# A change to a kernel

A Trainium2 kernel in raw Bass. Each change is traced through the code before it is run; then its result is given, and at the end why.

## The inputs

The reference program's inputs, by name, type and shape:

~~~text
L0_attn_x: float32 [4, 1024, 128]
L0_attn_log_A_diag: float32 [128, 16]
L0_attn_B_w: float32 [16, 128]
L0_attn_C_w: float32 [128, 16]
L0_attn_D_vec: float32 [128]
L0_ffn_ln1_w: float32 [128]
L0_ffn_ln1_b: float32 [128]
L0_ffn_ln2_w: float32 [128]
L0_ffn_ln2_b: float32 [128]
L0_ffn_conv_w: float32 [128, 1, 3]
L0_ffn_attn_w: float32 [128, 384]
L0_ffn_proj_w: float32 [128, 128]
L0_ffn_router_w: float32 [128, 4]
L0_ffn_expert_wv: float32 [4, 128, 1024]
L0_ffn_expert_proj: float32 [4, 512, 128]
~~~

## The kernel

This version passes the check below. Parts that the changes do not touch are left out, as marked.

~~~python
from contextlib import ExitStack
import numpy as np
import concourse.bass as bass
from concourse import mybir
F32 = mybir.dt.float32
BF16 = mybir.dt.bfloat16
U32 = mybir.dt.uint32
ALU = mybir.AluOpType
ACT = mybir.ActivationFunctionType
AX_X = mybir.AxisListType.X
P = 128
NB = 4
T = 1024
D = 128
S = 16
CH = 8
# ... lines 17 to 20 left out
KT = T // P
NE = 4
DFF = 512
FT = DFF // P
EPS = 1e-5
# ... lines 26 to 32 stand in the diff
HIGH = 0xFFFFF000
RATE_MAX = 1e4
SCALE = float(1.0 / np.sqrt(np.float32(HD)))
VC = 9
VW = 32
C_IDENT, C_HALF, C_MASKQ, C_MASKK = 0, P, 3 * P, 5 * P
C_COS = 7 * P
C_SIN = C_COS + T
C_DS = C_SIN + T
# ... lines 42 to 45 left out
C_ONE = C_CM + CH
# ... lines 47 to 49 left out
C_ER = C_TI + TILES
C_P = C_ER + NE
C_ID = C_P + 1
C_IDZ = C_ID + NB * CH
C_ALL = C_IDZ + 2 * NE
def constants():
# ... lines 56 to 64 left out
    freq = np.arange(T, dtype=np.float32)[None, :] * inv[:, None]
    d = n % 16 // 2
    c[:, C_COS:C_COS + T] = np.cos(freq)[d % (HD // 2)]
    c[:, C_SIN:C_SIN + T] = np.sin(freq)[d % (HD // 2)] * np.where(d < HD // 2, -1, 1)[:, None]
# ... lines 69 to 78 left out
    c[:, C_TI:C_TI + TILES] = np.arange(TILES)
    c[:, C_ER:C_ER + NE] = REGION * np.arange(NE) - 1
    c[:, C_P] = n
    c[:, C_ID:C_ID + NB * CH] = (np.arange(NB)[None, :, None] * T + CH * n[:, None, None]
                                 + np.arange(CH)[None, None, :]).reshape(P, NB * CH)
    c[:, C_IDZ:C_IDZ + 2 * NE] = NB * T + n[:, None] + P * np.arange(2 * NE)[None, :]
    return c
class Chain:
    def __init__(self, eng, sem):
        self.eng, self.sem, self.base, self.n = eng, sem, 0, 0
# ... lines 89 to 91 left out
    def sync(self):
        self.eng.wait_ge(self.sem, self.base + self.n)
    def link(self, ins):
        self.done(ins)
        self.sync()
# ... lines 97 to 104 left out
def exp_units():
    out = []
    for half in range(2):
        for j in range(4 * (half + 1)):
# ... lines 109 to 114 left out
EXPU = exp_units()
# ... lines 116 to 122 left out
def layer_kernel(nc, const, x, log_a, b_w, c_w, d_vec, ln1_w, ln1_b, ln2_w, ln2_b, conv_w,
                 attn_w, proj_w, router_w, expert_wv, expert_proj, out):
    ctx = ExitStack()
    with ctx:
        def sb(name, shape, dt=F32):
            return ctx.enter_context(nc.sbuf_tensor(name, shape, dt))
        def sem(name):
            return ctx.enter_context(nc.semaphore(name))
        cst = sb("cst", [P, C_COS])
        small = sb("small", [P, C_ALL - C_DS])
        def con(at, n):
            return small[:, at - C_DS:at - C_DS + n]
# ... lines 135 to 144 left out
        x1 = sb("x1", [P, NB, CH, D])
        v_all = sb("v_all", [P, NB, KT, NH, VC])
        o_all = sb("o_all", [P, NB, KT, D])
        eps_t = sb("eps_t", [P, 1])
        zero2 = sb("zero2", [2, T])
        region = nc.sbuf_base + 64 - nc.sbuf_base % 64
        class Region:
            def __init__(self):
                self.at = region
            def __call__(self, name, shape, dt=F32):
# ... lines 155 to 157 left out
                assert self.at <= nc.sbuf_usable_end, (name, self.at)
# ... lines 159 to 170 left out
        ra.at = max(ra.at, region + 8 * 4 * T * 2)
        hz = [ra(f"hz{u}", [P, CH, D]) for u in range(2)]
        cos = ra("cos", [P, T])
        sin = ra("sin", [P, T])
        hT = [ra(f"hT{u}", [P, T + 2]) for u in range(2)]
        hc = [ra(f"hc{u}", [P, T]) for u in range(2)]
        tq = [ra(f"tq{k}", [P, T]) for k in range(2)]
        tr = [ra(f"tr{k}", [P, T]) for k in range(2)]
        part = [[ra(f"part{k}_{j}", [P, T]) for j in range(2)] for k in range(2)]
# ... lines 180 to 198 left out
        rb = Region()
        qs, ks = [], []
        for g in range(HG):
            qs.append(rb(f"qs{g}", [P, 2, T], F32R))
            ks.append(rb(f"ks{g}", [P, 2, T], F32R))
        vs = [rb(f"vs{g}", [P, KT, 4, VW]) for g in range(2)]
        pT = [rb(f"pT{n}", [P, T]) for n in range(4)]
        oT = [rb(f"oT{n}", [P, 512]) for n in range(2)]
        mx = [rb(f"mx{n}", [P, 2, 2, KT]) for n in range(2)]
        mxb = [rb(f"mxb{n}", [P, 2, 2, 4]) for n in range(2)]
# ... lines 209 to 220 stand in the diff
        scc = [rc(f"scc{u}", [P, 2, CH]) for u in range(2)]
        lmax = rc("lmax", [P, CH])
        pick = rc("pick", [P, CH, NE])
        left = rc("left", [P, CH])
        rowc = rc("rowc", [P, NE])
        incl = rc("incl", [P, CH, NE])
        offs = rc("offs", [P, NE])
        last_row = rc("last_row", [P, NE])
        rank = rc("rank", [P, CH])
        count = rc("count", [P, NE])
        zero8 = rc("zero8", [P, CH])
# ... lines 232 to 238 stand in the diff
        jump_e = rc("jump_e", [P, NE])
        past = rc("past", [P, TILES, NE])
        past_j = rc("past_j", [P, TILES, NE])
# ... lines 242 to 265 stand in the diff
        s_set_act = sem("setup_act")
        s_set_dve = sem("setup_dve")
        s_set_pool = sem("setup_pool")
        s_set_pe = sem("setup_pe")
        s_x = [sem(f"x_loaded{u}") for u in range(2)]
# ... lines 271 to 310 left out
        s_oc = sem("half_copied")
        s_ot = sem("half_transposed")
        s_on = sem("half_normalised")
        s_otr = sem("o_transposed")
        s_oca = sem("o_turned")
# ... lines 316 to 323 stand in the diff
        s_lg = sem("logits_ready")
# ... lines 325 to 332 stand in the diff
        s_zrow = sem("zeros_ready")
        s_ysc = sem("expert_out_released")
        s_id = sem("token_numbers_kept")
        s_aT = sem("activations_transposed")
        s_aTc = sem("activations_turned")
        s_zero = sem("spare_rows_cleared")
# ... lines 339 to 361 stand in the diff
        MROW = 16 * 2
        HALF0 = sum(1 for e in EXPU if e[0] == 0)
        HEAD = 13
        TAILU = NEU - HEAD
        LAST = NEU + TAILU
        MAXIMA, OUT_0, OUT_1 = "maxima", "out 0", "out 1"
        RING = []
# ... lines 369 to 371 left out
        assert len(RING) % 3 == 0
# ... lines 373 to 376 left out
        AT_P = (2, 12, 23, 33)
# ... lines 378 to 382 left out
        def tile_turn(k, slot):
            if isinstance(k, int):
                return 16 * (k // 4 + 1)
            return 4 * (k - slot) + 16
        def stage(eng, b, g, first=False):
            q_g = q_parts[b].rearrange("g r j d s t -> g r (j d) (s t)")
            k_g = k_parts[b].rearrange("g r j d s t -> g r j d (s t)")
            for r in range(2):
# ... lines 391 to 397 left out
                if not first:
                    eng.dma_start(qs[g][64 * r + KR:64 * r + KM, :, :].bitcast(F32),
                                  zero2[:, :].unsqueeze(1).broadcast_to([2, 2, T])).then_inc(s_stage[g], 16)
        @block.sync
        def _(sp):
# ... lines 403 to 412 left out
            for dst, src in (
                (w_qkv[:, :], attn_w), (cos[:, :], const[:, C_COS:C_COS + T]),
                (sin[:, :], const[:, C_SIN:C_SIN + T]),
# ... lines 416 to 426 left out
            with sp.Fori(0, 2) as i:
# ... lines 428 to 442 left out
            stage(sp, 0, 1, first=True)
            sp.wait_ge(s_clear, 3)
            stage(sp, 0, 2, first=True)
            max_rows(0, 0)
            sp.wait_ge(s_clear, 4)
            stage(sp, 0, 3, first=True)
            def load_experts(two):
                for e in two:
                    sp.dma_start(w_exp[:, e, 0:2 * DFF], expert_wv[e]).then_inc(s_experts, 16)
                    sp.dma_start(w_exp[:, e, 2 * DFF:WE].rearrange("p (f d) -> p f d", d=D),
# ... lines 453 to 464 left out
            with sp.Fori(1, NB - 1) as b:
# ... lines 466 to 477 left out
            sp.dma_start(h_sorted[NE * REGION:ROWS, :].rearrange("(e p) d -> p e d", p=P),
                         zrow[:, NE:2 * NE, :]).then_inc(s_zero, 16)
            sp.wait_ge(s_plan, 1)
            for e in range(NE):
                row = sp.value_load(tail[0:1, e:e + 1], min_val=0, max_val=ROWS - P)
                sp.dma_start(h_sorted[bass.ds(row, P), :], zrow[:, e, :]).then_inc(s_tail, 16)
            rows = [sp.value_load(tile_row[0:1, k:k + 1], min_val=0, max_val=ROWS - P) for k in range(4)]
            sp.wait_ge(s_zero, 16)
            sp.wait_ge(s_tail, 16 * NE)
            for u in range(2):
                sp.wait_ge(s_scat[u], 16 * 2 * CH)
            for k in range(4):
                sp.dma_start(h_row[k][:, :], h_sorted[bass.ds(rows[k], P), :]).then_inc(s_hrow[k], 16)
# ... lines 491 to 496 stand in the diff
                for j in range(4):
# ... lines 498 to 517 stand in the diff
            def tp(out_, in_, k=P):
                return nc.tensor.transpose(out_, in_, ident[0:k, 0:k])
            pe.sem_inc(s_mr, MR_CREDIT)
            pe.sem_inc(s_ex, EX_CREDIT)
            for u in range(2):
                pe.sem_inc(s_vc[u], VC_CREDIT)
                pe.sem_inc(s_rope[u], ROPE_CREDIT)
            pe.sem_inc(s_oc, OC_CREDIT)
# ... lines 526 to 533 left out
            with pe.Fori(0, 2) as i:
# ... lines 535 to 603 left out
            def take_bank(n, what):
                at, m = RING.index(what) - 3, n
                while True:
# ... lines 607 to 610 left out
                    before = RING[at]
                    if isinstance(before, int):
                        pe.wait_ge(s_mr, NMU * m + before + 1 + MR_CREDIT)
# ... lines 614 to 617 left out
                    if before in (OUT_0, OUT_1) and not (isinstance(m, int) and m < 2):
                        pe.wait_ge(s_on, 2 * (m - 2) + (1 if before == OUT_0 else 2))
# ... lines 620 to 648 left out
            def exp_unit(n, g, idx):
                half, j, q0, nq, heads = EXPU[idx]
# ... lines 651 to 668 left out
            def weigh(n, par, idx):
                half, j, q0, nq, heads = EXPU[idx]
# ... lines 671 to 675 left out
                if j == 0:
                    pe.wait_ge(s_oc, 2 * n + half + OC_CREDIT)
# ... lines 678 to 686 left out
            def turn_max(n, par, bank):
                pe.wait_ge(s_mg, n + 1)
                pe.sem_inc(s_mgr, 1)
                tp(ps[0:64, bank, 0:P], mxs[par][:, :, :, :, :].rearrange("p r j s t -> p (r j s t)")).then_inc(s_mt, 1)
            def turn_out(n, half, bank=5):
                pe.wait_ge(s_oc, 2 * n + half + 1 + OC_CREDIT)
# ... lines 693 to 707 left out
            def turn_o(b):
# ... lines 709 to 713 left out
                elif b < NB - 1:
                    pe.wait_ge(s_x2, b)
# ... lines 716 to 804 left out
            def turn_tile(k, s4):
                pe.wait_ge(s_hrow[s4], tile_turn(k, s4))
                if not isinstance(k, int) or k > 0:
                    pe.wait_ge(s_hTt, k)
                tp(ps[:, HBANK, 0:P], h_row[s4][:, 0:D]).then_inc(s_tT, 1)
# ... lines 810 to 824 left out
            def down(k, s2, first=False):
                e = expert(k)
                pe.wait_ge(s_aTc, k + 1)
                if not first:
                    pe.wait_ge(s_yr, k)
# ... lines 830 to 850 left out
            turn_activations(TILES - 2, 0)
            down(TILES - 3, 1)
            turn_activations(TILES - 1, 1)
            down(TILES - 2, 0)
            down(TILES - 1, 1)
        @block.scalar
        def _(act):
            A = nc.scalar.activation
            for u in range(2):
                act.sem_inc(s_stored[u], STORED_CREDIT)
            act.sem_inc(s_pv, PV_CREDIT)
            for g in range(HG):
                act.sem_inc(s_stage[g], STAGE_CREDIT)
            act.sem_inc(s_ot, OT_CREDIT)
            act.wait_ge(s_params, 16 * 8)
            A(lg_d[:, :], lg_d[:, :], ACT.Exp)
            A(lg_g[:, :], lg_g[:, :], ACT.Exp).then_inc(s_set_act, 1)
            act.wait_ge(s_set_dve, 2)
            A(pu[:, :], aT[:, :], ACT.Exp, scale=small[:, C_PU - C_DS:C_PU - C_DS + 1])
            for r in range(CH):
                at = C_PI - C_DS + r
                A(pi[:, r, :], aT[:, :], ACT.Exp, scale=small[:, at:at + 1])
                last = A(ph[:, r, :], aG[:, :], ACT.Exp, scale=-float(r + 1))
# ... lines 874 to 876 left out
            for i in range(2):
                for u in range(2):
                    act.wait_ge(s_xtr[u], i + 1)
                    A(xT[u][:, 0:4, :], ps[:, 4 * u, :].rearrange("p (r c) -> p r c", c=P),
                      ACT.Copy).then_inc(s_xTa[u], 1)
                for u in range(2):
                    for m in range(2):
                        act.wait_ge(s_var[u], 2 * i + m + 1)
                        src = mv[u][:, :, 1] if m == 0 else sc[u][:, 3, :]
                        A(sc[u][:, 4 * m, :], src, ACT.Sqrt, bias=eps_t[:, 0:1]).then_inc(s_sd[u], 1)
                    act.wait_ge(s_hzt[u], i + 1)
                    slots = hT[u][:, 2:T + 2].rearrange("c (p r) -> c r p", r=CH)
                    for h in range(2):
                        last = A(slots[:, 4 * h:4 * h + 4, :],
                                 ps[:, 4 * u + 2 + h, :].rearrange("c (r p) -> c r p", p=P),
                                 ACT.Identity, scale=vecs[:, 0:1], bias=vecs[:, 1:2])
                    last.then_inc(s_hT[u], 1)
                if i == 1:
                    for g in range(HG):
                        A(qs[g][:, :, :], cos[:, :].unsqueeze(1).broadcast_to([P, 2, T]), ACT.Identity, scale=0.0)
                        A(ks[g][:, :, :], cos[:, :].unsqueeze(1).broadcast_to([P, 2, T]), ACT.Identity, scale=0.0,
                          bias=con(C_ONE, 1)).then_inc(s_clear, 1)
                        if g == 0:
# ... lines 900 to 902 left out
                            stage(act, 0, 0, first=True)
                for u in range(2):
                    act.wait_ge(s_v[u], i + 1)
                    for h in range(2):
                        last = A(v_all[:, 2 * i + u, 4 * h:4 * h + 4, :, 0:HD],
                                 ps[:, 4 * u + h, :].rearrange("p (t h d) -> p t h d", t=4, d=HD), ACT.Copy)
                    last.then_inc(s_vc[u], 1)
            def negate_max(n, first=False, bank=ring_bank(MAXIMA)):
                act.wait_ge(s_mt, n + 1)
                if not first:
                    act.wait_ge(s_mrow, MROW * n)
                A(m_neg[:, :], ps[0:64, bank, 0:P], ACT.Copy, scale=-1.0).then_inc(s_mn, 1)
            def copy_out(n, half):
                units = HALF0 if half == 0 else NEU
                act.wait_ge(s_pv, NEU * n + units + PV_CREDIT)
                act.wait_ge(s_ot, 2 * n + half - 1 + OT_CREDIT)
                A(oT[half][:, :], ps[:, 4, :], ACT.Copy).then_inc(s_oc, 1)
            def beside(at):
                for b in range(NB):
                    if at == AT_O[b] + 1:
                        if b == 0:
                            act.wait_ge(s_es, NEU * (4 * NB - 2))
                        act.wait_ge(s_otr, b + 1)
# ... lines 926 to 934 stand in the diff
                          bias=vecs[:, 3:4]).then_inc(s_h2, 1)
            def exp_unit(n, k):
                half, j, q0, nq, heads = EXPU[k]
                act.wait_ge(s_es, NEU * n + k + 1)
# ... lines 939 to 941 left out
                A(pT[k % 4][:, 0:w].rearrange("p (r q) -> p r q", r=2), ps[:, pair:pair + 2, 0:w // 2],
                  ACT.Exp, scale=SCALE).then_inc(s_ex, 1)
# ... lines 944 to 960 left out
            with act.Fori(1, NB) as b:
# ... lines 962 to 968 left out
            def turned(k, s2, first=False):
                act.wait_ge(s_tT, k + 1)
                if not first:
                    act.wait_ge(s_gv, 2 * (k - 1))
                A(hT_t[s2][:, :], ps[:, 6, 0:P], ACT.Identity, scale=vecs[:, 2:3], bias=vecs[:, 3:4]
                  ).then_inc(s_hTt, 1)
            def silu(k, s2, first=False):
                act.wait_ge(s_gv, 2 * k + 1)
                if not first:
                    act.wait_ge(s_av, k - 1)
                A(gate[s2][:, :], ps[:, 2 * s2, :], ACT.Silu).then_inc(s_sg, 1)
            def activations_turned(k, s2, first=False):
                act.wait_ge(s_aT, k + 1)
                if not first:
                    act.wait_ge(s_yy, k - 1)
                A(act_T[s2][:, :, :].rearrange("p f t -> p (f t)"), ps[:, 4 + s2, :], ACT.Copy
                  ).then_inc(s_aTc, 1)
            def work(k, j, start=4):
                silu(k, j % 2, first=(start < 2))
                turned(k + 1, (j + 1) % 2, first=(start < 1))
                if start > 0:
                    activations_turned(k - 1, (j + 1) % 2, first=(start < 3))
            A(table_c[:, 0:1], eps_t[:, 0:1], ACT.Silu)
            turned(0, 0, first=True)
            for k in range(4):
                work(k, k, k)
            with act.Fori(1, TILES // 4 - 1) as m:
                for j in range(4):
                    work(4 * m + j, j)
            for j in range(3):
                work(TILES - 4 + j, j)
# ... lines 1000 to 1016 stand in the diff
            chain = Chain(dve, s_dve)
            for u in range(2):
                dve.sem_inc(s_low[u], LOW_CREDIT)
            def merge_halves(to, stats, tmp):
                m0, m1, v0, v1 = (stats[:, :, c] for c in (1, 4, 2, 5))
                V.tensor_tensor(tmp[:, 0, :], m0, m1, ALU.add)
                V.tensor_tensor(tmp[:, 1, :], m0, m1, ALU.subtract)
                chain.link(V.tensor_tensor(tmp[:, 2, :], v0, v1, ALU.add))
                V.tensor_scalar(to[:, :, 0], tmp[:, 0, :], 0.5, None, ALU.mult)
                chain.link(V.scalar_tensor_tensor(out=tmp[:, 3, :], in0=tmp[:, 1, :], scalar=0.25,
                                                  in1=tmp[:, 1, :], op0=ALU.mult, op1=ALU.mult))
                return V.scalar_tensor_tensor(out=to[:, :, 1], in0=tmp[:, 2, :], scalar=1.0 / D,
                                              in1=tmp[:, 3, :], op0=ALU.mult, op1=ALU.add)
            V.memset(eps_t[:, :], EPS)
# ... lines 1031 to 1037 left out
            V.tensor_scalar(d_one[:, :], d_one[:, :], 1.0, None, ALU.add)
            V.tensor_copy(c_rep[:, :, :], cw_d[:, :].unsqueeze(1).broadcast_to([P, CH, S]))
            dve.wait_ge(s_set_act, 1)
            V.tensor_scalar(a_rep[:, :, :], lg_d[:, :].unsqueeze(1).broadcast_to([P, CH, S]),
# ... lines 1042 to 1051 left out
            V.tensor_tensor(w_state[:, :, :], pu[:, :].unsqueeze(2).broadcast_to([P, D, S]),
                            small[:, 0:S].unsqueeze(1).broadcast_to([P, D, S]), ALU.mult)
            chain.link(V.tensor_tensor(phc[:, :, :], ph[:, :, :],
                                       cG[:, :].unsqueeze(1).broadcast_to([P, CH, G]), ALU.mult))
            for g in range(G):
                V.tensor_tensor(w_carry[:, g, :, :], phc[:, :, g].unsqueeze(2).broadcast_to([P, CH, 8]),
                                small[:, C_DD - C_DS:C_DD - C_DS + 8].unsqueeze(1).broadcast_to([P, CH, 8]),
                                ALU.mult)
            for r in range(CH):
                at = C_CM - C_DS + r
                last = V.scalar_tensor_tensor(
                    out=w_chunk[:, :, r, :], in0=pi[:, r, :].rearrange("p (g e) -> p g e", e=8),
                    scalar=small[:, at:at + 1], in1=cT[:, :].rearrange("p (g e) -> p g e", e=8),
                    op0=ALU.mult, op1=ALU.mult)
# ... lines 1066 to 1068 left out
            base = chain.n
            with dve.Fori(0, 2) as i:
                chain.base, chain.n = base + A_CHAIN * i, 0
# ... lines 1072 to 1079 left out
                for u in range(2):
                    dve.wait_ge(s_u[u], i + 1)
                    chain.link(V.tensor_tensor_scan(hs[u][:, 1:G * P + 1], decay[:, :, :].rearrange("p g c -> p (g c)"),
                                                    banks(4 * u, 4), 0.0, ALU.mult, ALU.add))
# ... lines 1084 to 1087 left out
                def first_moments(u):
                    dve.wait_ge(s_y[u], i + 1)
                    for r in range(CH):
                        last = V.bn_stats(st[u][:, r, :], mixed(u)[:, r, :, :])
                    chain.link(last)
                    merge_halves(mv[u], st[u], hv[u]).then_inc(s_var[u], 1)
                def normalise_mixed(u):
# ... lines 1095 to 1105 left out
                    V.reciprocal(sc[u][:, 5, :], sc[u][:, 4, :]).then_inc(s_x1[u], 1)
                def convolve(u):
                    dve.wait_ge(s_hT[u], i + 1)
                    for k in range(3):
                        if k == 0:
                            ins = V.tensor_scalar(hc[u][:, :], hT[u][:, 0:T], vecs[:, 4:5], None, ALU.mult)
                        else:
                            ins = V.scalar_tensor_tensor(out=hc[u][:, :], in0=hT[u][:, k:T + k],
                                                         scalar=vecs[:, 4 + k:5 + k], in1=hc[u][:, :],
                                                         op0=ALU.mult, op1=ALU.add)
                        if k < 2:
                            chain.link(ins)
                        else:
                            ins.then_inc(s_hc[u], 1)
                def turn(u, k):
                    dve.wait_ge(s_qk[u], 2 * i + k + 1)
                    dve.wait_ge(s_low[k], 2 * i + u + LOW_CREDIT)
                    V.tensor_tensor(tq[k][:, :], banks(4 * u, 2), cos[:, :], ALU.mult)
                    V.tensor_tensor(tr[k][:, :], banks(4 * u + 2, 2), sin[:, :], ALU.mult
                                    ).then_inc(s_rope[u], 1)
                    dve.wait_ge(s_rope[u], 2 * i + k + 1 + ROPE_CREDIT)
                    V.tensor_tensor(tq[k][:, :], tq[k][:, :], tr[k][:, :], ALU.add).then_inc(s_sum[k], 1)
                    dve.wait_ge(s_sum[k], 2 * i + u + 1)
                    dve.wait_ge(s_stored[k], 32 * (2 * i + u) + STORED_CREDIT)
                    V.tensor_scalar(part[k][0][:, :].bitcast(U32), tq[k][:, :].bitcast(U32), HIGH, None,
# ... lines 1131 to 1141 left out
                assert chain.n == A_CHAIN, chain.n
            chain.base, chain.n = base + 2 * A_CHAIN, 0
# ... lines 1144 to 1150 left out
            def combine(n, par):
                dve.wait_ge(s_mr, NMU * (n + 1) + MR_CREDIT)
                chain.link(V.tensor_tensor(mx[par][:, :, :, 4:8], mx[par][:, :, :, 4:8], mxb[par][:, :, :, :], ALU.max))
                high, low = mxs[par][:, :, 0, :, :], mxs[par][:, :, 1, :, :]
                chain.link(V.tensor_scalar(high.bitcast(U32), mx[par][:, :, :, :].bitcast(U32), HIGH, None,
                                           ALU.bitwise_and))
                V.tensor_tensor(low, mx[par][:, :, :, :], high, ALU.subtract).then_inc(s_mg, 1)
            def normalise(n, b, eg, half, bank=5):
                dve.wait_ge(s_ot, 2 * n + half + 1 + OT_CREDIT)
                o = ps[:, bank, :].rearrange("p (t h d) -> p t h d", t=4, h=4)
                chain.link(V.reciprocal(rden[half][:, :, :], o[:, :, :, HD]))
                dst = o_all[:, b, 4 * half:4 * half + 4, 32 * eg:32 * eg + 32].rearrange(
                    "p t (h d) -> p t h d", d=HD)
                V.tensor_tensor(dst, o[:, :, :, 0:HD], rden[half][:, :, :].unsqueeze(3).broadcast_to([P, 4, 4, HD]),
                                ALU.mult).then_inc(s_on, 1)
# ... lines 1166 to 1179 left out
            B_CHAIN = 16
            base = chain.base + chain.n
            with dve.Fori(1, NB) as b:
                chain.base, chain.n = base + B_CHAIN * (b - 1), 0
                for g in range(HG):
# ... lines 1185 to 1201 stand in the diff
            def add_and_normalise(b):
                u = b % 2
                dve.wait_ge(s_pj, b + 1)
                if b == 0:
                    V.memset(zero8[:, :], 0.0)
                    V.memset(count[:, :], 0.0)
                if b > 1:
                    dve.wait_ge(s_acc, b - 1)
# ... lines 1210 to 1222 stand in the diff
                lg = ps[:, BANK_L[b], 0:CH * NE].rearrange("p (r e) -> p r e", e=NE)
                chain.link(V.tensor_reduce(lmax[:, :], lg, AX_X, ALU.max))
                chain.link(V.tensor_tensor(pick[:, :, :], lg, lmax[:, :].unsqueeze(2).broadcast_to([P, CH, NE]),
                                           ALU.is_ge))
                chain.link(V.tensor_scalar(left[:, :], pick[:, :, 0], -1.0, 1.0, ALU.mult, ALU.add))
                for e in range(1, NE):
                    chain.link(V.tensor_tensor(pick[:, :, e], pick[:, :, e], left[:, :], ALU.mult))
                    if e < NE - 1:
                        chain.link(V.tensor_tensor(left[:, :], left[:, :], pick[:, :, e], ALU.subtract))
                V.tensor_reduce(rowc[:, :], pick[:, :, :].rearrange("p r e -> p e r"), AX_X, ALU.add
                                ).then_inc(s_rc, 1)
                for e in range(NE):
                    last = V.tensor_tensor_scan(incl[:, :, e], pick[:, :, e], zero8[:, :], 0.0, ALU.add, ALU.add)
                chain.link(last)
            def choose_rows(b):
                dve.wait_ge(s_rp, b + 1)
                chain.link(V.tensor_tensor(offs[:, :], ps[:, BANK_R[b], 0:NE], count[:, :], ALU.add))
                V.tensor_tensor(count[:, :], ps[:, BANK_R[b], NE:2 * NE], count[:, :], ALU.add)
                chain.link(V.tensor_tensor(offs[:, :], offs[:, :], con(C_ER, NE), ALU.add))
                chain.link(V.tensor_tensor(incl[:, :, :], incl[:, :, :],
                                           offs[:, :].unsqueeze(1).broadcast_to([P, CH, NE]), ALU.add))
                chain.link(V.tensor_tensor(incl[:, :, :], incl[:, :, :], pick[:, :, :], ALU.mult))
                chain.link(V.tensor_reduce(rank[:, :], incl[:, :, :], AX_X, ALU.add))
                V.tensor_copy(dest[:, b, :], rank[:, :]).then_inc(s_dest, 1)
            for at in range(AT_END):
# ... lines 1248 to 1250 left out
                for b in range(NB):
                    if at == AT_P[b]:
                        add_and_normalise(b)
                    if at == AT_L[b]:
                        pick_experts(b)
                    if at == AT_R[b]:
# ... lines 1257 to 1263 stand in the diff
            chain.link(V.tensor_scalar(offs[:, :], count[:, :], con(C_P, 1), None, ALU.add))
            V.tensor_reduce(tiles_e[:, :], above[:, :, :], AX_X, ALU.add)
            chain.link(V.tensor_tensor(last_row[:, :], offs[:, :], con(C_ER, NE), ALU.add))
            chain.link(V.tensor_scalar(tail[:, :], last_row[:, :], 1.0, None, ALU.add))
            chain.link(V.tensor_copy(cum_e[:, :], tiles_e[:, :]))
            for e in range(1, NE):
                chain.link(V.tensor_tensor(cum_e[:, e:e + 1], cum_e[:, e:e + 1], cum_e[:, e - 1:e], ALU.add))
            V.tensor_scalar(jump_e[:, :], tiles_e[:, :], -float(P), float(REGION), ALU.mult, ALU.add)
            chain.link(V.tensor_tensor(past[:, :, :], con(C_TI, TILES).unsqueeze(2).broadcast_to([P, TILES, NE]),
                                       cum_e[:, :].unsqueeze(1).broadcast_to([P, TILES, NE]), ALU.is_ge))
            chain.link(V.tensor_tensor(past_j[:, :, :], past[:, :, :],
                                       jump_e[:, :].unsqueeze(1).broadcast_to([P, TILES, NE]), ALU.mult))
            V.tensor_reduce(tile_f[:, 0, :], past[:, :, :], AX_X, ALU.add)
            chain.link(V.tensor_reduce(tile_f[:, 1, :], past_j[:, :, :], AX_X, ALU.add))
            V.tensor_scalar(tile_expert[:, :], tile_f[:, 0, :], float(NE - 1), None, ALU.min)
            V.scalar_tensor_tensor(out=tile_row[:, :], in0=con(C_TI, TILES), scalar=float(P), in1=tile_f[:, 1, :],
                                   op0=ALU.mult, op1=ALU.add).then_inc(s_plan, 1)
            def weigh_values(k, s2, first=False):
                dve.wait_ge(s_gv, 2 * k + 2)
                dve.wait_ge(s_sg, k + 1)
                if not first:
                    dve.wait_ge(s_aT, k - 1)
                V.tensor_tensor(act_v[s2][:, :], ps[:, 2 * s2 + 1, :], gate[s2][:, :], ALU.mult
                                ).then_inc(s_av, 1)
            def keep_numbers(k, s4, first=False):
# ... lines 1289 to 1332 stand in the diff
                w = w_qkv[:, k * D:(k + 1) * D].rearrange("c (g s r a d) -> c g s r a d", s=2, r=2, a=2, d=HD // 2)
                f = w_qk[:, k * D:(k + 1) * D].rearrange("c (g r a d s) -> c g r a d s", s=2, r=2, a=2, d=HD // 2)
                o = w_rot[:, k * D:(k + 1) * D].rearrange("c (g r a d s) -> c g r a d s", s=2, r=2, a=2, d=HD // 2)
                for s in range(2):
                    for a in range(2):
                        G_.tensor_copy(f[:, :, :, a, :, s], w[:, :, s, :, a, :])
                        G_.tensor_copy(o[:, :, :, a, :, s], w[:, :, s, :, 1 - a, :])
            pool.wait_ge(s_set_act, 2)
            G_.tensor_copy(decay[:, :, :], ph[:, CH - 1, :].unsqueeze(2).broadcast_to([P, G, P])
                           ).then_inc(s_pool, 1)
            pool.wait_ge(s_pool, 2)
            G_.memset(decay[:, :, 0:1], 0.0).then_inc(s_set_pool, 1)
            with pool.Fori(0, 2) as i:
                for u in range(2):
                    pool.wait_ge(s_xtr[u], i + 1)
                    G_.tensor_tensor(xt[u][:, :, :], xt[u][:, :, :], d_one[:, :].unsqueeze(1).broadcast_to([P, CH, D]),
                                     ALU.mult).then_inc(s_xd[u], 1)
                for u in range(2):
                    pool.wait_ge(s_x1[u], i + 1)
                    G_.tensor_tensor(hz[u][:, :, :], x1[:, 2 * i + u, :, :],
                                     sc[u][:, 5, :].unsqueeze(2).broadcast_to([P, CH, D]), ALU.mult
                                     ).then_inc(s_hz[u], 1)
                for u in range(2):
                    m = 2 * i + u
                    for k in range(2):
                        pool.wait_ge(s_high[k], m + 1)
                        G_.tensor_tensor(part[k][1][:, :], tq[k][:, :], part[k][0][:, :], ALU.subtract
# ... lines 1360 to 1363 left out
            for n in range(2):
                G_.memset(vs[n][:, :, :, :].rearrange("p t h c -> p (t h c)"), 0.0).then_inc(s_vclear, 1)
            def values(n, b, g):
                pool.wait_ge(s_vclear, 2)
                G_.tensor_copy(vs[g % 2][:, :, :, 0:VC], v_all[:, b, :, 4 * g:4 * g + 4, :]
# ... lines 1369 to 1372 left out
                pool.wait_ge(s_pv, NEU * (g - 1) + PV_CREDIT)
                values(g, 0, g)
            with pool.Fori(1, NB) as b:
                for g in range(HG):
                    n = 4 * b + g
# ... lines 1378 to 1413 stand in the diff
_OUTS = [((NB, T, D), "float32")]
def kernel(**inputs):
    import numpy as _np
    import concourse.bacc as _bacc
# ... lines 1418 to 1421 left out
    for name, a in [("constants", constants())] + [(n, inputs[n]) for n in _INS]:
        a = _np.ascontiguousarray(a)
        arrays[f"in_{name}_dram"] = a
        args.append(nc.dram_tensor(f"in_{name}_dram", a.shape, _mybir.dt.from_np(a.dtype), kind="ExternalInput").ap())
    for i, (shape, dtype) in enumerate(_OUTS):
        dt = _mybir.dt.from_np(_np.dtype(dtype))
        args.append(nc.dram_tensor(f"out_{i}_dram", shape, dt, kind="ExternalOutput").ap())
# ... lines 1429 to 1431 left out
~~~

## The check

Each version is built for the chip and then run in the instruction-level simulator with its race detector on. The run must end, and the outputs must be finite and agree with the reference within bounds. A version can fail by a data race, a semaphore race, a deadlock, NaN or inf, wrong values, a read of memory that it has not written, or a refusal by the build. The simulator fills memory that was never written with NaN and refuses most reads of bytes that still belong to an earlier tile.

## Change 1, to the kernel above

~~~diff
--- before.py
+++ after.py
@@ -26,7 +26,8 @@
 TILES = NB * KT + NE
 REGION = NB * T + P
 ROWS = NE * REGION + NE * P
-DI = D + 1
+DR = 2 * D + 1
+ROOT_START = float(0xDF3759DF)
 WE = 2 * DFF + FT * D
 MASKED = -1e30
 F32R = mybir.dt.float32r
@@ -209,12 +210,13 @@
         mxs = [rb(f"mxs{n}", [P, 2, 2, 2, KT]) for n in range(2)]
         m_neg = rb("m_neg", [64, P])
         rden = [rb(f"rden{n}", [P, 4, 4]) for n in range(2)]
+        w_exp_at = rb.at
         w_exp = rb("w_exp", [P, NE, WE])
+        zz = [rb(f"zz{u}", [P, CH, DR]) for u in range(2)]
         rc = Region()
         turned_c = [rc(f"turned_c{u}", [P, T]) for u in range(2)]
         x2 = [rc(f"x2{u}", [P, CH, D]) for u in range(2)]
         table_c = rc("table_c", [P, 2])
-        zz = [rc(f"zz{u}", [P, CH, DI]) for u in range(2)]
         stc = [rc(f"stc{u}", [P, CH, 6]) for u in range(2)]
         mvc = [rc(f"mvc{u}", [P, CH, 2]) for u in range(2)]
         hvc = [rc(f"hvc{u}", [P, 4, CH]) for u in range(2)]
@@ -232,7 +234,7 @@
         dest = rc("dest", [P, NB, CH], U32)
         assert rc.at <= region + 4 * 4 * T * 2
         tail = rc("tail", [P, NE], U32)
-        zrow = rc("zrow", [P, 2 * NE, DI])
+        zrow = rc("zrow", [P, 2 * NE, DR])
         above = rc("above", [P, NE, NB * KT])
         tiles_e = rc("tiles_e", [P, NE])
         cum_e = rc("cum_e", [P, NE])
@@ -242,24 +244,28 @@
         tile_f = rc("tile_f", [P, 2, TILES])
         tile_expert = rc("tile_expert", [P, TILES], U32)
         tile_row = rc("tile_row", [P, TILES], U32)
-        h_row = [rc(f"h_row{k}", [P, DI]) for k in range(4)]
+        h_row = [rc(f"h_row{k}", [P, DR]) for k in range(4)]
+        acc_row = [rc(f"acc_row{k}", [P, D]) for k in range(4)]
+        sum_row = rc("sum_row", [P, 4, D])
+        st_row = rc("st_row", [P, 4, 6])
+        mv_row = rc("mv_row", [P, 4, 2])
+        hv_row = rc("hv_row", [P, 4, 4])
+        sc_row = rc("sc_row", [P, 4, 4])
         hT_t = [rc(f"hT_t{k}", [P, P]) for k in range(2)]
         gate = [rc(f"gate{k}", [P, DFF]) for k in range(2)]
         act_v = [rc(f"act_v{k}", [P, DFF]) for k in range(2)]
         act_T = [rc(f"act_T{k}", [P, FT, P]) for k in range(2)]
         y_row = [rc(f"y_row{k}", [P, D]) for k in range(4)]
         y_id = [rc(f"y_id{k}", [P, 1], U32) for k in range(4)]
-        yg = rc("yg", [P, NB, CH, D])
-        assert rc.at <= rb.at - 4 * NE * WE
+        assert rc.at <= w_exp_at
         ps = ctx.enter_context(nc.psum_tensor("ps", [P, 8, 512], F32))
         def banks(a, n):
             return ps[:, a:a + n, :].rearrange("p a c -> p (a c)")
         q_parts = nc.dram_tensor("q_parts", (NB, HG, 2, 2, HD, 2, T), F32, kind="Internal").ap()
         k_parts = nc.dram_tensor("k_parts", (NB, HG, 2, 2, HD, 2, T), F32, kind="Internal").ap()
-        h_sorted = nc.dram_tensor("h_sorted", (ROWS, DI), F32, kind="Internal").ap()
-        y_rows = nc.dram_tensor("y_rows", (NB * T + 2 * NE * P, D), F32, kind="Internal").ap()
+        h_sorted = nc.dram_tensor("h_sorted", (ROWS, DR), F32, kind="Internal").ap()
         x_v = x.rearrange("b (p r) d -> b p r d", r=CH)
-        out_v = out.rearrange("b (p r) d -> b p r d", r=CH)
+        out_rows = out.rearrange("b t d -> (b t) d")
         s_params = sem("params_loaded")
         s_weights = sem("weights_loaded")
         s_experts = sem("experts_loaded")
@@ -316,8 +322,6 @@
         s_pj = sem("projected")
         s_x2 = sem("x2_ready")
         s_acc = sem("x1_x2_summed")
-        s_varc = sem("variance2_ready")
-        s_sdc = sem("deviation2_ready")
         s_zz = sem("zz_ready")
         s_zt = sem("zz_transposed")
         s_h2 = sem("h2_turned")
@@ -325,8 +329,6 @@
         s_rc = sem("rows_counted")
         s_rp = sem("ranks_ready")
         s_dest = sem("rows_chosen")
-        s_varf = [sem(f"variance3_ready{u}") for u in range(2)]
-        s_sdf = [sem(f"deviation3_ready{u}") for u in range(2)]
         s_scat = [sem(f"tokens_scattered{u}") for u in range(2)]
         s_plan = sem("tiles_planned")
         s_tail = sem("tails_cleared")
@@ -339,23 +341,18 @@
         s_hrow = [sem(f"tokens_loaded{k}") for k in range(4)]
         s_tT = sem("tokens_transposed")
         s_hTt = sem("tokens_turned")
+        s_keep = sem("residuals_kept")
+        s_row = sem("rows_normalised")
         s_gv = sem("gate_value_ready")
         s_sg = sem("gate_silu_ready")
         s_av = sem("activations_ready")
         s_yy = sem("expert_out_ready")
         s_yr = sem("expert_out_copied")
         s_yst = [sem(f"expert_out_stored{k}") for k in range(4)]
-        s_yg = [sem(f"expert_out_loaded{u}") for u in range(2)]
-        s_fin = [sem(f"sum_ready{u}") for u in range(2)]
-        s_res = [sem(f"result_ready{u}") for u in range(2)]
-        s_nb = [sem(f"shift_ready{u}") for u in range(2)]
-        s_resa = [sem(f"result_ready_act{u}") for u in range(2)]
-        s_out = [sem(f"result_stored{u}") for u in range(2)]
         block = ctx.enter_context(nc.Block())
         VC_CREDIT = ROPE_CREDIT = LOW_CREDIT = 1
         STORED_CREDIT = 16
         MR_CREDIT, EX_CREDIT, PV_CREDIT, OC_CREDIT, OT_CREDIT = 2, 2, 4, 1, 2
-        OUT_CREDIT, RES_CREDIT = 16, 1
         NMU, NEU = len(MAXU), len(EXPU)
         STAGE = 16 * 14
         STAGE_CREDIT = 16 * 2
@@ -491,6 +488,7 @@
             def load_tile(k, slot):
                 sp.wait_ge(s_tT, k - 3)
                 sp.wait_ge(s_id, k - 3)
+                sp.wait_ge(s_keep, k - 3)
                 row = sp.value_load(tile_row[0:1, bass.ds(k, 1)], min_val=0, max_val=ROWS - P)
                 sp.dma_start(h_row[slot][:, :], h_sorted[bass.ds(row, P), :]).then_inc(s_hrow[slot], 16)
             with sp.Fori(1, TILES // 4) as m:
@@ -498,20 +496,6 @@
                     load_tile(4 * m + j, j)
             for k in range(4):
                 sp.wait_ge(s_yst[k], tile_turn(TILES - 4 + k, k))
-            for i in range(2):
-                for u in range(2):
-                    b = 2 * i + u
-                    if i > 0:
-                        sp.wait_ge(s_yg[u], 16 * i)
-                    sp.dma_start(yg[:, b, :, :], y_rows[b * T:(b + 1) * T, :].rearrange("(p r) d -> p r d", r=CH)
-                                 ).then_inc(s_yg[u], 16)
-            with sp.Fori(0, 2) as i:
-                for u in range(2):
-                    sp.wait_ge(s_res[u], i + 1 + RES_CREDIT)
-                    sp.wait_ge(s_resa[u], i + 1 + RES_CREDIT)
-                    sp.dma_start(out_v[2 * i + u], zz[u][:, :, 0:D]).then_inc(s_out[u], 16)
-            for u in range(2):
-                sp.wait_ge(s_out[u], 32 + OUT_CREDIT)
         @block.tensor
         def _(pe):
             mm = nc.tensor.matmul
@@ -926,9 +910,6 @@
                         if b > 1:
                             act.wait_ge(s_lg, b - 1)
                         A(turned_c[b % 2][:, :], banks(BANK_O[b], 2), ACT.Copy).then_inc(s_oca, 1)
-                    if at == AT_P[b] + 4:
-                        act.wait_ge(s_varc, b + 1)
-                        A(scc[b % 2][:, 0, :], mvc[b % 2][:, :, 1], ACT.Sqrt, bias=eps_t[:, 0:1]).then_inc(s_sdc, 1)
                     if at == AT_Z[b] + 1:
                         act.wait_ge(s_zt, b + 1)
                         A(turned_c[b % 2][:, :], banks(BANK_O[b], 2), ACT.Identity, scale=vecs[:, 2:3],
@@ -1000,17 +981,6 @@
             silu(TILES - 1, 1)
             activations_turned(TILES - 2, 0)
             activations_turned(TILES - 1, 1)
-            A(table_c[:, 1:2], eps_t[:, 0:1], ACT.Sqrt)
-            with act.Fori(0, 2) as i:
-                for u in range(2):
-                    act.wait_ge(s_varf[u], i + 1)
-                    A(scc[u][:, 0, :], mvc[u][:, :, 1], ACT.Sqrt, bias=eps_t[:, 0:1]).then_inc(s_sdf[u], 1)
-                    act.wait_ge(s_nb[u], i + 1)
-                    act.wait_ge(s_out[u], 16 * i + OUT_CREDIT)
-                    for r in range(CH // 2, CH):
-                        last = A(zz[u][:, r, 0:D], x2[u][:, r, :], ACT.Identity, scale=scc[u][:, 1, r:r + 1],
-                                 bias=hvc[u][:, 0, r:r + 1])
-                    last.then_inc(s_resa[u], 1)
         @block.vector
         def _(dve):
             V = nc.vector
@@ -1185,17 +1155,23 @@
                     step(4 * b + g, g, b - 1 if g < 2 else b)
                 assert chain.n == B_CHAIN, chain.n
             chain.base, chain.n = base + B_CHAIN * (NB - 1), 0
-            def moments(u, signal):
+            def inverse_root(y, var, half, t):
+                chain.link(V.tensor_scalar(half, var, EPS, None, ALU.add))
+                chain.link(V.tensor_scalar(y.bitcast(U32), half.bitcast(U32), 1, None, ALU.logical_shift_right))
+                V.tensor_scalar(half, half, 0.5, None, ALU.mult)
+                chain.link(V.tensor_scalar(y.bitcast(U32), y.bitcast(U32), -1.0, ROOT_START, ALU.mult, ALU.add))
+                for _ in range(3):
+                    chain.link(V.tensor_tensor(t, y, y, ALU.mult))
+                    chain.link(V.tensor_tensor(t, t, half, ALU.mult))
+                    chain.link(V.scalar_tensor_tensor(out=y, in0=t, scalar=1.5, in1=y, op0=ALU.subtract, op1=ALU.mult))
+            def moments(u):
                 for r in range(CH):
                     last = V.bn_stats(stc[u][:, r, :], x2[u][:, r, :])
                 chain.link(last)
-                merge_halves(mvc[u], stc[u], hvc[u]).then_inc(signal, 1)
-            def normal(u, signal, slots=CH):
-                chain.link(V.reciprocal(scc[u][:, 1, :], scc[u][:, 0, :]))
-                if slots < CH:
-                    V.scalar_tensor_tensor(out=hvc[u][:, 0, :], in0=mvc[u][:, :, 0], scalar=-1.0,
-                                           in1=scc[u][:, 1, :], op0=ALU.mult, op1=ALU.mult).then_inc(s_nb[u], 1)
-                for r in range(slots):
+                chain.link(merge_halves(mvc[u], stc[u], hvc[u]))
+            def normal(u, signal):
+                inverse_root(scc[u][:, 1, :], mvc[u][:, :, 1], hvc[u][:, 0, :], hvc[u][:, 1, :])
+                for r in range(CH):
                     last = V.tensor_scalar(zz[u][:, r, 0:D], x2[u][:, r, :], mvc[u][:, r, 0:1],
                                            scc[u][:, 1, r:r + 1], ALU.subtract, ALU.mult)
                 last.then_inc(signal, 1)
@@ -1210,13 +1186,11 @@
                 V.tensor_tensor(x2[u][:, :, :], x1[:, b, :, :],
                                 banks(BANK_P[b], 2).rearrange("p (r d) -> p r d", d=D), ALU.add).then_inc(s_x2, 1)
                 dve.wait_ge(s_x2, b + 1)
-                moments(u, s_varc)
+                moments(u)
                 if b > 1:
                     dve.wait_ge(s_scat[u], 16 * CH * (b // 2))
-                V.tensor_copy(zz[u][:, :, D:DI].bitcast(U32),
+                V.tensor_copy(zz[u][:, :, 2 * D:DR].bitcast(U32),
                               con(C_ID + b * CH, CH).unsqueeze(2))
-                dve.wait_ge(s_sdc, b + 1)
-                dve.wait_ge(s_varc, b + 1)
                 normal(u, s_zz)
             def pick_experts(b):
                 dve.wait_ge(s_lg, b + 1)
@@ -1257,7 +1231,7 @@
                         choose_rows(b)
                 if at == AT_R[2]:
                     chain.link(V.memset(zrow[:, :, :], 0.0))
-                    V.tensor_copy(zrow[:, :, D:DI].bitcast(U32), con(C_IDZ, 2 * NE).unsqueeze(2)
+                    V.tensor_copy(zrow[:, :, 2 * D:DR].bitcast(U32), con(C_IDZ, 2 * NE).unsqueeze(2)
                                   ).then_inc(s_zrow, 1)
             V.tensor_tensor(above[:, :, :], count[:, :].unsqueeze(2).broadcast_to([P, NE, NB * KT]),
                             con(C_K, NB * KT).unsqueeze(1).broadcast_to([P, NE, NB * KT]), ALU.is_gt)
@@ -1289,44 +1263,58 @@
                 dve.wait_ge(s_hrow[s4], tile_turn(k, s4))
                 if not first:
                     dve.wait_ge(s_yst[s4], tile_turn(k, s4) - 16)
-                V.tensor_copy(y_id[s4][:, :], h_row[s4][:, D:DI].bitcast(U32)).then_inc(s_id, 1)
-            def copy_y(k, s4, first=False):
+                V.tensor_copy(y_id[s4][:, :], h_row[s4][:, 2 * D:DR].bitcast(U32)).then_inc(s_id, 1)
+            def add_residual(k, s4):
                 dve.wait_ge(s_yy, k + 1)
+                dve.wait_ge(s_keep, k + 1)
+                V.tensor_tensor(sum_row[:, s4, :], ps[:, 7, 0:D], acc_row[s4][:, :], ALU.add).then_inc(s_yr, 1)
+                dve.wait_ge(s_yr, k + 1)
+                chain.link(V.bn_stats(st_row[:, s4, :], sum_row[:, s4, :]))
+            def finish_row(k, s4, first=False):
                 if not first:
                     dve.wait_ge(s_yst[s4], tile_turn(k, s4) - 16)
-                V.tensor_copy(y_row[s4][:, :], ps[:, 7, 0:D]).then_inc(s_yr, 1)
+                V.tensor_scalar(y_row[s4][:, :], sum_row[:, s4, :], mv_row[:, s4, 0:1], sc_row[:, 0, s4:s4 + 1],
+                                ALU.subtract, ALU.mult).then_inc(s_row, 1)
+            def merge_four():
+                chain.link(merge_halves(mv_row, st_row, hv_row))
+            def root_four():
+                inverse_root(sc_row[:, 0, :], mv_row[:, :, 1], sc_row[:, 1, :], sc_row[:, 2, :])
+            def turn_of_rows(k, j, start=8):
+                s4 = (j + 2) % 4
+                if s4 == 0 and start > 5:
+                    root_four()
+                if start > 5:
+                    finish_row(k - 6, s4, first=(start <= 9 and isinstance(k, int) and k < 10))
+                if start > 1:
+                    add_residual(k - 2, s4)
+                    if s4 == 3:
+                        merge_four()
             for k in range(8):
                 weigh_values(k, k % 2, first=(k < 2))
                 keep_numbers(k, k % 4, first=(k < 4))
-                if k > 1:
-                    copy_y(k - 2, (k - 2) % 4, first=(k - 2 < 4))
-            with dve.Fori(2, TILES // 4) as m:
+                turn_of_rows(k, k % 4, k)
+            for k in range(8, 12):
+                weigh_values(k, k % 2)
+                keep_numbers(k, k % 4)
+                turn_of_rows(k, k % 4)
+            base, before = chain.base + chain.n, chain.n
+            F_CHAIN = 19
+            with dve.Fori(3, TILES // 4) as m:
+                chain.base, chain.n = base - 3 * F_CHAIN + F_CHAIN * m, 0
                 for j in range(4):
                     weigh_values(4 * m + j, j % 2)
                     keep_numbers(4 * m + j, j)
-                    copy_y(4 * m + j - 2, (j + 2) % 4)
-            copy_y(TILES - 2, 2)
-            copy_y(TILES - 1, 3)
-            F_CHAIN = 8
-            base = chain.base + chain.n
-            with dve.Fori(0, 2) as i:
-                chain.base, chain.n = base + F_CHAIN * i, 0
-                for u in range(2):
-                    dve.wait_ge(s_resa[u], i + RES_CREDIT)
-                    dve.wait_ge(s_fin[u], i + 1)
-                    moments(u, s_varf[u])
-                    dve.wait_ge(s_out[u], 16 * i + OUT_CREDIT)
-                    dve.wait_ge(s_sdf[u], i + 1)
-                    dve.wait_ge(s_varf[u], i + 1)
-                    normal(u, s_res[u], CH // 2)
+                    turn_of_rows(4 * m + j, j)
                 assert chain.n == F_CHAIN, chain.n
+            chain.base, chain.n = base - 3 * F_CHAIN + F_CHAIN * (TILES // 4), 0
+            turn_of_rows(TILES, 0)
+            turn_of_rows(TILES + 1, 1)
+            root_four()
+            for k in range(4):
+                finish_row(TILES - 4 + k, k)
         @block.gpsimd
         def _(pool):
             G_ = nc.gpsimd
-            for u in range(2):
-                pool.sem_inc(s_out[u], OUT_CREDIT)
-                pool.sem_inc(s_res[u], RES_CREDIT)
-                pool.sem_inc(s_resa[u], RES_CREDIT)
             G_.memset(v_all[:, :, :, :, :].rearrange("p b t h c -> p (b t h c)"), 1.0).then_inc(s_pool, 1)
             pool.wait_ge(s_weights, 16 * 10)
             for k in range(2):
@@ -1378,36 +1366,41 @@
                     pool.wait_ge(s_pv, NEU * (n - 1) + PV_CREDIT)
                     values(n, b, g)
             for b in range(NB):
-                if b > 0:
-                    pool.wait_ge(s_x2, b)
-                    G_.tensor_tensor(x1[:, b - 1, :, :], x1[:, b - 1, :, :], x2[(b - 1) % 2][:, :, :], ALU.add
-                                     ).then_inc(s_acc, 1)
+                pool.wait_ge(s_x2, b + 1)
+                if b > 1:
+                    pool.wait_ge(s_scat[b % 2], 16 * CH * (b // 2))
+                G_.tensor_tensor(zz[b % 2][:, :, D:2 * D], x1[:, b, :, :], x2[b % 2][:, :, :], ALU.add
+                                 ).then_inc(s_acc, 1)
+                pool.wait_ge(s_acc, b + 1)
                 pool.wait_ge(s_dest, b + 1)
                 pool.wait_ge(s_zz, b + 1)
                 for r in range(CH):
                     G_.indirect_dma_start(
                         out=h_sorted, out_offset=bass.IndirectOffsetOnAxis(ap=dest[:, b, r:r + 1], axis=0),
                         in_=zz[b % 2][:, r, :], in_offset=None).then_inc(s_scat[b % 2], 16)
-            pool.wait_ge(s_x2, NB)
-            G_.tensor_tensor(x1[:, NB - 1, :, :], x1[:, NB - 1, :, :], x2[(NB - 1) % 2][:, :, :], ALU.add
-                             ).then_inc(s_acc, 1)
+            def keep_residual(k, s4, first=False):
+                pool.wait_ge(s_hrow[s4], tile_turn(k, s4))
+                if not first:
+                    pool.wait_ge(s_yr, k - 3)
+                pool.sem_inc(s_ysc, 1)
+                G_.tensor_copy(acc_row[s4][:, :], h_row[s4][:, D:2 * D]).then_inc(s_keep, 1)
             def scatter_tile(k, s4):
                 pool.wait_ge(s_id, k + 1)
-                pool.wait_ge(s_yr, k + 1)
+                pool.wait_ge(s_row, k + 1)
                 pool.sem_inc(s_ysc, 1)
-                G_.indirect_dma_start(out=y_rows, out_offset=bass.IndirectOffsetOnAxis(ap=y_id[s4][:, 0:1], axis=0),
-                                      in_=y_row[s4][:, :], in_offset=None).then_inc(s_yst[s4], 16)
-            with pool.Fori(0, TILES // 4) as m:
+                G_.indirect_dma_start(out=out_rows, out_offset=bass.IndirectOffsetOnAxis(ap=y_id[s4][:, 0:1], axis=0),
+                                      in_=y_row[s4][:, :], in_offset=None, bounds_check=NB * T - 1,
+                                      oob_is_err=False).then_inc(s_yst[s4], 16)
+            for k in range(4):
+                keep_residual(k, k, first=True)
+                if k > 1:
+                    scatter_tile(k - 2, k - 2)
+            with pool.Fori(1, TILES // 4) as m:
                 for j in range(4):
-                    scatter_tile(4 * m + j, j)
-            pool.wait_ge(s_acc, NB)
-            with pool.Fori(0, 2) as i:
-                for u in range(2):
-                    pool.wait_ge(s_yg[u], 16 * (i + 1))
-                    pool.wait_ge(s_res[u], i + RES_CREDIT)
-                    pool.wait_ge(s_resa[u], i + RES_CREDIT)
-                    G_.tensor_tensor(x2[u][:, :, :], yg[:, 2 * i + u, :, :], x1[:, 2 * i + u, :, :], ALU.add
-                                     ).then_inc(s_fin[u], 1)
+                    keep_residual(4 * m + j, j)
+                    scatter_tile(4 * m + j - 2, (j + 2) % 4)
+            scatter_tile(TILES - 2, 2)
+            scatter_tile(TILES - 1, 3)
 _INS = ["L0_attn_x", "L0_attn_log_A_diag", "L0_attn_B_w", "L0_attn_C_w", "L0_attn_D_vec", "L0_ffn_ln1_w",
         "L0_ffn_ln1_b", "L0_ffn_ln2_w", "L0_ffn_ln2_b", "L0_ffn_conv_w", "L0_ffn_attn_w", "L0_ffn_proj_w",
         "L0_ffn_router_w", "L0_ffn_expert_wv", "L0_ffn_expert_proj"]
~~~

### Trace

1. The hunks in order.
- Constants: `DI` (129) becomes `DR` (257), and `ROOT_START` is new.
- Space: `zz` moves from `rc` to `rb` after `w_exp` and widens. `zrow` and `h_row` widen. `acc_row`, `sum_row`, `st_row`, `mv_row`, `hv_row`, `sc_row` are new, `yg` goes, and the assert is now against `w_exp_at`.
- DRAM: `h_sorted` widens, `y_rows` goes, `out_rows` is a view of `out`.
- Semaphores: `s_varc`, `s_sdc`, `s_varf`, `s_sdf`, `s_yg`, `s_fin`, `s_res`, `s_nb`, `s_resa`, `s_out` go. `s_keep` and `s_row` come.
- SP: `load_tile` also waits on `s_keep`, and the final load and store loops go.
- ACT: the later Sqrt uses and the final normalisation go.
- DVE: `inverse_root`, `moments`, `normal`, `add_residual`, `finish_row`, `merge_four`, `root_four`, `turn_of_rows`, and a loop from 3 with `F_CHAIN = 19`.
- Pool: the sum goes into `zz[..., D:2D]`, `keep_residual` is new, and `scatter_tile` writes `out_rows` with a bounds check.

2. Space. `zz` takes 2·8·257·4 = 16448 bytes in `rb`. In `rc`, `yg` frees 4·8·128·4 = 16384 bytes. The additions there are `zrow` +4096, `h_row` +2048, `acc_row` 2048, `sum_row` 2048, and about 350 for the small tiles. That sum shrinks. The end of `rb` cannot be formed, since the region base rests on tensors in left-out lines.

3. `inverse_root` arithmetic. Is the start constant wrong, given the sign bit in 0xDF3759DF? For a variance of 1.0 the bits are 0x3F800000, shifted 0x1FC00000, and the difference is 0xBF7759DF, about -0.966. The update is `(t - 1.5) * y`, which flips the sign each time: positive, negative, positive after three. An odd count gives the positive root. The vector ALU is fp32, so the integer loses about 8 low bits. Three Newton steps absorb that, and 3.2e9 stays below 2^32. The shift is a separate instruction with an integer immediate, in raw-bit form like the existing `HIGH` mask. The value is sound.

4. Chaining inside `inverse_root`. `half` is scaled without a link, and is read two links later by `t * half`. Linked instructions follow it on the in-order vector queue, so their completion covers it. `y` and `t` are linked at each write. In `normal`, `half` and `t` are `hvc` rows 0 and 1, whose last readers finish before `chain.link(merge_halves(...))` returns. This closes.

5. Chain count for the loop. `root_four` has 3 + 9 = 12 links, four `add_residual` calls give 4, and `merge_four` has 2 inside plus 1, so 3. The total is 19, equal to `F_CHAIN`. `TILES` is 32 + 4 = 36, so m runs from 3 to 8. At m = 3 the base is `base - 57 + 57`. After the loop it is `base - 57 + 171`, which is six trips of 19. The assert holds.

6. Pool half of the token scatter. `zz[b % 2][:, :, D:2 * D]` is written after `s_x2 >= b + 1`, and for b > 1 after `s_scat[b % 2] >= 128 * (b // 2)`. It is waited for by `pool.wait_ge(s_acc, b + 1)`. The vector writes cover columns 0:D and 2D. `x2` reuse at b = 2 waits `s_acc >= 1`, which says batch 0's sum has read it. No collision appears.

7. Reuse of `h_row` and `acc_row`. `load_tile(k)` waits `s_tT`, `s_id` and `s_keep` at k - 3, so all three readers of tile k - 4 are done. `keep_residual(k)` waits `s_yr >= k - 3`, so `add_residual(k - 4)` has read the slot. The data are protected; whether these waits can all be met depends on the queue orders.

8. Vector order by hand. `turn_of_rows(k, ...)` has `if start > 5: finish_row(k - 6, ...)` and `if start > 1: add_residual(k - 2, s4)`.
- k = 2: `add_residual(0)`, needs `s_keep >= 1`.
- k = 3: `add_residual(1)`, needs 2.
- k = 4: `add_residual(2)`, needs 3.
- k = 5: `add_residual(3)`, needs `s_keep >= 4`, then `merge_four()`.
- k = 6: `root_four()`, then `finish_row(0)`, the first increment of `s_row`.

9. Pool order by hand. The prologue is `keep_residual(k, k, first=True)` and `if k > 1: scatter_tile(k - 2, k - 2)`. It gives keep 0, keep 1, keep 2, scatter 0, keep 3, scatter 1. After keep 2, `s_keep` is 3. `scatter_tile(0)` then runs `pool.wait_ge(s_row, k + 1)`, which is `s_row >= 1`.

10. Can both proceed? `s_row` is raised only by `finish_row`. Its first call is in vector turn 6. Turn 5 comes before it and stops at `dve.wait_ge(s_keep, k + 1)` with k = 3, so it needs 4. The fourth increment is in `keep_residual(3)`, which stands behind `scatter_tile(0)` on the Pool queue. Pool waits for Vector turn 6, and Vector turn 5 waits for Pool. Is there a credit? Both semaphores are new in this diff. The `sem_inc` calls that it adds are on `s_ysc` only, and unchanged lines cannot name `s_row` or `s_keep`. The cycle stands on every schedule.

11. Could an earlier wait hide it or break it? Tiles 0 to 3 are loaded without `s_keep`. `load_tile(4)` needs `s_keep >= 1`, and `load_tile(5)` needs 2; Pool has given 3. `down(k)` waits `s_yr >= k`, met through tile 3 by turns 2 to 4. So Vector reaches turn 5 and stops there.

12. Remaining places. A middle trip shows the same shape: `scatter_tile(4m - 2)` needs `finish_row(4m - 2)` at turn 4m + 4, while turn 4m + 3 needs `keep_residual(4m + 1)`. `finish_row` reads `sum_row` before `add_residual` writes the same slot, in order on one strict FIFO engine. Spare rows carry numbers from `NB * T` up, and `bounds_check=NB * T - 1` with `oob_is_err=False` drops them. Whether the skipped rows still count towards `s_yst` is something the Trainium skill does not say.

13. Weighing. The arithmetic, chain counts and slot protection hold. The circular wait between `s_row >= 1` on Pool and `s_keep >= 4` on Vector is certain, and comes before any output row is scattered. A space refusal remains possible only through unseen totals. The forecast is a run that stops with Pool at `scatter_tile(0)` and Vector at `add_residual(3)`.

Verdict before the run: it deadlocks (chance of passing: 3 in 100).

### Result

The version deadlocked.

~~~text
DeadlockException: Deadlock detected!
simulate(): machine quiescent with 6 timeline(s) still parked — deadlock:
  Core 0: PL waits for DVE, DVE waits for PL.
  The program has branches, so an instruction said to be still to come may never run.
  Core 0: PL is stuck at I-9119 (EventSemaphore, just before kernel.py:1391): rows_normalised (Sem208) is 0 and must be >= 1. DVE I-8488 (TensorScalarPtr, kernel.py:1276) would add 1, but comes 36 instructions after I-8427, where DVE is stuck; 15 more instructions would add to it.
  Core 0: DVE is stuck at I-8427 (TensorCopy, kernel.py:1266): expert_out_stored0 (Sem214) is 0 and must be >= 16. PL I-9122 (DMACopy, kernel.py:1391) would add 16, but comes 2 instructions after I-9119, where PL is stuck; 1 more instruction would add to it.
  Core 0: SP is stuck at I-9272 (FusedRegOps, just before kernel.py:492): residuals_kept (Sem207) is 3 and must be >= 4. PL I-9125 (TensorCopy, kernel.py:1386) would add 1, but comes 4 instructions after I-9119, where PL is stuck; 4 more instructions would add to it.
  Core 0: PE is stuck at I-9331 (FusedRegOps, just before kernel.py:816): expert_out_copied (Sem213) is 2 and must be >= 3. DVE I-8430 (TensorTensor, kernel.py:1270) would add 1, but comes 2 instructions after I-8427, where DVE is stuck; 13 more instructions would add to it.
  Core 0: ACT is stuck at I-6360 (EventSemaphore, just before kernel.py:960): gate_value_ready (Sem209) is 12 and must be >= 13. PE I-4672 (Matmult, kernel.py:800) adds 1 on each pass of its loop, and PE is stuck in that loop at I-9331; 15 more instructions would add to it.
~~~

## Trying a fix

Pool stops in `scatter_tile(0)`: `rows_normalised` is 0, not 1. Vector stops in `keep_numbers(4)`: `expert_out_stored0` is 0, not 16. That wait protects `y_id[0]` until tile 0 is scattered, but `finish_row(0)` now comes in turn 6, after `keep_numbers(4)` in turn 4. The new `turn_of_rows` delay set this off; four number slots filled at turn k cannot span six turns. Behind it stands the cycle of steps 8 to 10: `scatter_tile(0)` precedes `keep_residual(3)`, which turn 5 needs. The loop repeats both. A repair must carry each number to `finish_row` and let Pool keep residuals further ahead. Taking the number beside the sum, at turn k + 2, fits four slots: `finish_row` reads a slot just before its next write. Eight `y_id` slots would need loops of eight tiles.

~~~diff
--- before.py
+++ after.py
@@ -248,4 +248,5 @@
         acc_row = [rc(f"acc_row{k}", [P, D]) for k in range(4)]
         sum_row = rc("sum_row", [P, 4, D])
+        id_row = rc("id_row", [P, 4], U32)
         st_row = rc("st_row", [P, 4, 6])
         mv_row = rc("mv_row", [P, 4, 2])
@@ -1260,9 +1261,7 @@
                 V.tensor_tensor(act_v[s2][:, :], ps[:, 2 * s2 + 1, :], gate[s2][:, :], ALU.mult
                                 ).then_inc(s_av, 1)
-            def keep_numbers(k, s4, first=False):
+            def keep_numbers(k, s4):
                 dve.wait_ge(s_hrow[s4], tile_turn(k, s4))
-                if not first:
-                    dve.wait_ge(s_yst[s4], tile_turn(k, s4) - 16)
-                V.tensor_copy(y_id[s4][:, :], h_row[s4][:, 2 * D:DR].bitcast(U32)).then_inc(s_id, 1)
+                V.tensor_copy(id_row[:, s4:s4 + 1], h_row[s4][:, 2 * D:DR].bitcast(U32)).then_inc(s_id, 1)
             def add_residual(k, s4):
                 dve.wait_ge(s_yy, k + 1)
@@ -1274,4 +1273,5 @@
                 if not first:
                     dve.wait_ge(s_yst[s4], tile_turn(k, s4) - 16)
+                V.tensor_copy(y_id[s4][:, :], id_row[:, s4:s4 + 1])
                 V.tensor_scalar(y_row[s4][:, :], sum_row[:, s4, :], mv_row[:, s4, 0:1], sc_row[:, 0, s4:s4 + 1],
                                 ALU.subtract, ALU.mult).then_inc(s_row, 1)
@@ -1287,4 +1287,5 @@
                     finish_row(k - 6, s4, first=(start <= 9 and isinstance(k, int) and k < 10))
                 if start > 1:
+                    keep_numbers(k - 2, s4)
                     add_residual(k - 2, s4)
                     if s4 == 3:
@@ -1292,9 +1293,7 @@
             for k in range(8):
                 weigh_values(k, k % 2, first=(k < 2))
-                keep_numbers(k, k % 4, first=(k < 4))
                 turn_of_rows(k, k % 4, k)
             for k in range(8, 12):
                 weigh_values(k, k % 2)
-                keep_numbers(k, k % 4)
                 turn_of_rows(k, k % 4)
             base, before = chain.base + chain.n, chain.n
@@ -1304,5 +1303,4 @@
                 for j in range(4):
                     weigh_values(4 * m + j, j % 2)
-                    keep_numbers(4 * m + j, j)
                     turn_of_rows(4 * m + j, j)
                 assert chain.n == F_CHAIN, chain.n
@@ -1394,12 +1392,10 @@
             for k in range(4):
                 keep_residual(k, k, first=True)
-                if k > 1:
-                    scatter_tile(k - 2, k - 2)
             with pool.Fori(1, TILES // 4) as m:
                 for j in range(4):
                     keep_residual(4 * m + j, j)
-                    scatter_tile(4 * m + j - 2, (j + 2) % 4)
-            scatter_tile(TILES - 2, 2)
-            scatter_tile(TILES - 1, 3)
+                    scatter_tile(4 * m + j - 4, j)
+            for k in range(4):
+                scatter_tile(TILES - 4 + k, k)
 _INS = ["L0_attn_x", "L0_attn_log_A_diag", "L0_attn_B_w", "L0_attn_C_w", "L0_attn_D_vec", "L0_ffn_ln1_w",
         "L0_ffn_ln1_b", "L0_ffn_ln2_w", "L0_ffn_ln2_b", "L0_ffn_conv_w", "L0_ffn_attn_w", "L0_ffn_proj_w",
~~~

Before `scatter_tile(k)` Pool has now kept residuals through tile k + 4, while `finish_row(k)` needs them only through k + 3. `y_id` is rewritten only behind the wait in `finish_row`. Chain counts stay, and the added tile holds 16 bytes. The later `s_id` also delays `load_tile`, but likely no further than the tensor queue allows. Bounds-checked scatters, write-after-read in `sum_row` and the root's accuracy are still unrun, so some risk of a second fault remains. Chance of passing: 70 in 100.

The patched version failed with a data race.

~~~text
RaceCondition: Single-core race (core 0)
WRITE(id_row_174) without proper synchronization with prior op READ(id_row_174) which is DVE instruction #1246, but this WRITE is only synchronized with DVE instructions through #1245.
Prior Instruction I-8480 : DVE TensorCopy wait:S[dve_step]>=247 out=[dt.uint32@y_id0_191_set:[[1, 128], [1, 1]]] in=[dt.uint32@id_row_174_set:[[4, 128], [1, 1]]] 
Current Instruction I-8483 : DVE TensorCopy wait:S[tokens_loaded0]>=32 out=[dt.uint32@id_row_174_set:[[4, 128], [1, 1]]] in=[dt.uint32@h_row0_165_set+256:[[257, 128], [1, 1]]]  update:S[token_numbers_kept]++1
~~~

### A second try, on top of the first

The first fault is gone: Vector passes `keep_numbers` for tile 4, and Pool is no longer named. But the patch fell short. The message names `id_row`: `finish_row(0)` reads a slot in I-8480, Vector instruction #1246, and in the same turn `keep_numbers(4)` writes it in I-8483, synchronized only through #1245. The wait between them is on `tokens_loaded0`, which says nothing of that read; queue order alone does not satisfy the race detector. Change 1 left the same gap for `sum_row`, which `finish_row` reads before `add_residual` writes it, so step 12's appeal to queue order falls too. `finish_row` is also the reader that `merge_four` and `root_four` must follow. A wait on `s_row` inside `finish_row` covers its copy and normalisation, and thus all four tiles.

~~~diff
--- before.py
+++ after.py
@@ -1276,4 +1276,5 @@
                 V.tensor_scalar(y_row[s4][:, :], sum_row[:, s4, :], mv_row[:, s4, 0:1], sc_row[:, 0, s4:s4 + 1],
                                 ALU.subtract, ALU.mult).then_inc(s_row, 1)
+                dve.wait_ge(s_row, k + 1)
             def merge_four():
                 chain.link(merge_halves(mv_row, st_row, hv_row))
~~~

The normalisation raises `s_row` to k + 1 after the copy before it on the same queue, so the wait covers the reads of `id_row`, `sum_row`, `mv_row` and `sc_row`. Its increment is already issued, hence no new cycle, and it stands outside `Chain`, so the count stays 19. Still unrun are the loop's later trips, the spare rows dropped by the bounds check and the final values. Chance of passing: 77 in 100.

The patched version passed the check.

The pass confirms both patches together: the run ends, race-free, with agreeing values; the patched version was not run on a chip. The fault is cured. Given up is slack: `load_tile` waits for numbers that are now kept two turns later. The pass shows that this wait can be met; whether it holds the loads back rests on left-out tensor lines. The wait after the last four `finish_row` calls protects no later write. Try two's "Vector passes `keep_numbers` for tile 4" is false: the race is at that write. Its "Change 1 left the same gap for `sum_row`" is false too. In change 1 `keep_numbers(k)` waits for the scatter of tile k - 4, which waits for `finish_row(k - 4)`, so the later write in `add_residual(k)` is ordered, though by a wait that cannot be met. The first patch dropped that wait and put `keep_residual(k)` ahead of `scatter_tile(k - 4)`, and so opened the gap.

## Why change 1 failed

In-order streams deadlock when each waits for an increment behind the other's stop. Before the change, `copy_y` raised `s_yr` two turns after a number was kept, so the scatter was released before its slot came round.

The first patch, not change 1, broke a second rule, which the check enforces: between two compute instructions on the Vector queue, a write must be ordered by a wait or an explicit drain after the slot's earlier read. Whether a chip would show that fault was not run.

A chip would hang on the first fault too, since the Trainium skill's page on debugging hangs names unsatisfiable semaphore waits as a cause (not run).

The trace in hindsight. The Pool half was right, the Vector half named a later wait. Steps 8 and 9 came closest, but step 8 left out `keep_numbers`.

Step 11, "So Vector reaches turn 5 and stops there": it stops in turn 4, at `s_yst[0] >= 16`. Step 11, "met through tile 3 by turns 2 to 4": `s_yr` ends at 2, and PE parks needing 3. Step 13, "Vector at `add_residual(3)`": it is at `keep_numbers(4, 0)`. Step 10 makes the same error in saying that turn 5 stops at `s_keep`: that cycle is in the code, but Vector never reaches it.

Step 12, "in order on one strict FIFO engine", is no protection in the check: the second run refused the same pattern on `id_row`. Only that ground is false: in change 1 the wait on `s_yst` in `keep_numbers` orders the `sum_row` write, so "slot protection" in step 13 is not refuted by that run.

Step 2, "about 350 for the small tiles": 96 + 32 + 64 + 64 = 256 bytes.

The space doubt of step 2, resting on left-out lines, is settled: the version built. The `s_yst` doubt of step 12 is settled for the simulator: 36 tiles of 128 rows exceed the 4096 tokens, so rows were skipped, and the patched version still met SP's final `s_yst` waits.

To carry over. When a change puts a later stage between a slot's fill and its release, compare the stage's distance in turns with the slot count, and walk every wait of each turn on both queues, helpers called beside the changed one included. Then look for an order made by waits or an explicit drain, through another engine if need be, from each slot's last read to its next write; the check asks for it between two Vector instructions too. When a patch moves or drops a wait, look again for what else that wait ordered.
